# A change to a kernel

A Trainium2 kernel in Tile for eight cores. Each change is traced through the code before it is run; then its result is given, and at the end why.

## The inputs

From the reference program:

~~~python
kernel_name = 'mk_adaln_d1_jaxref_r4_c55e5d'
_drawn_inputs = setup_float32
def setup_float32(seed: int=0):
    np.random.seed(seed)
    _w = jnp.asarray
    def _L0_attn_setup():
        import jax, jax.numpy as jnp
        import numpy as np
        B, T = (4, 512)
        D_MODEL = 256
        N_HEADS = 8
        HEAD_DIM = 64
        KV_LRANK = 64
        def _orthogonalize_per_head(w):
            chunks = w.reshape(N_HEADS, HEAD_DIM, D_MODEL)
            def ns(m):
                A = m @ m.T
                Bm = 1.5 * jnp.eye(HEAD_DIM, dtype=m.dtype) - 0.5 * A
                return Bm @ m
            return jax.vmap(ns)(chunks).reshape(w.shape)
        key = jax.random.key(0)
        ks = jax.random.split(key, 6)
        def lin(k, out_dim, in_dim):
            bound = 1.0 / np.sqrt(in_dim)
            return jax.random.uniform(k, (out_dim, in_dim), jnp.float32, -bound, bound)
        Wq = _orthogonalize_per_head(lin(ks[0], N_HEADS * HEAD_DIM, D_MODEL))
        return {'x': jax.random.normal(ks[1], (B, T, D_MODEL), jnp.float32), 'Wq': Wq, 'Wkv_down': lin(ks[2], KV_LRANK, D_MODEL), 'Wk_up': lin(ks[3], N_HEADS * HEAD_DIM, KV_LRANK), 'Wv_up': lin(ks[4], N_HEADS * HEAD_DIM, KV_LRANK), 'Wo': lin(ks[5], D_MODEL, N_HEADS * HEAD_DIM)}
    _L0_attn_in = _L0_attn_setup()
    def _L0_ffn_setup():
        import jax, jax.numpy as jnp
        import numpy as np
        R = 64
        key = jax.random.key(0)
        k1, k2, k3 = jax.random.split(key, 3)
        B, S, D_IN, D_OUT = (8, 1024, 256, 256)
        x = jax.random.normal(k1, (B, S, D_IN), dtype=jnp.float32)
        weight = jax.random.normal(k2, (D_OUT, D_IN), dtype=jnp.float32) * (1.0 / np.sqrt(D_IN))
        disha = jax.random.normal(k3, (R, D_OUT), dtype=jnp.float32) * 0.01
        return {'x': x, 'weight': weight, 'disha': disha}
    _L0_ffn_in = _L0_ffn_setup()
    _L0_c = _w((lambda *s: np.random.randn(*s).astype(np.float32) * 0.05)(16, 256))
    _L0_wmod = _w((lambda *s: np.random.randn(*s).astype(np.float32) * 0.05)(256, 6 * 256) * 256 ** (-0.5))
    _d = {'L0_attn_x': _L0_attn_in['x'], 'L0_attn_Wq': _L0_attn_in['Wq'], 'L0_attn_Wkv_down': _L0_attn_in['Wkv_down'], 'L0_attn_Wk_up': _L0_attn_in['Wk_up'], 'L0_attn_Wv_up': _L0_attn_in['Wv_up'], 'L0_attn_Wo': _L0_attn_in['Wo'], 'L0_ffn_weight': _L0_ffn_in['weight'], 'L0_ffn_disha': _L0_ffn_in['disha'], 'L0_c': _L0_c, 'L0_wmod': _L0_wmod}
    _x0 = _d['L0_attn_x']
    _d['L0_attn_x'] = jax.random.normal(jax.random.fold_in(jax.random.key(0), 1), (16, 1024, 256), dtype=_x0.dtype)
    del _x0
    return _d
def setup_float32(seed=0):
    import zlib
    import numpy as np
    out = dict(_drawn_inputs(seed))
    spreads = {}
    factors = {'L0_attn_Wq': 8.0,
     'L0_attn_Wkv_down': 8.0,
     'L0_attn_Wk_up': 8.0,
     'L0_attn_Wv_up': 8.0,
     'L0_attn_Wo': 8.0,
     'L0_ffn_weight': 5.997,
     'L0_ffn_disha': 37.496}
    for name, (base, spread) in spreads.items():
        noise = np.random.default_rng([zlib.crc32(name.encode()), seed]).standard_normal(out[name].shape)
        drawn = base * np.exp(spread * noise) if base else spread * noise
        out[name] = jnp.asarray(drawn.astype(out[name].dtype))
    for name, factor in factors.items():
        out[name] = (out[name] * factor).astype(out[name].dtype)
    return out
def setup_inputs():
    return {k: jnp.asarray(v).astype(jnp.bfloat16) for k, v in setup_float32(0).items()}
~~~

## The kernel

This version passes the check below.

~~~python
import concourse.tile as tile
from concourse import bass, mybir
from concourse.libnrt import (
    PhysicalAddress,
    get_dma_mask_from_physical,
    logical_to_physical_core_id,
)
from concourse.masks import make_identity
F32 = mybir.dt.float32
F16 = mybir.dt.float16
BF = mybir.dt.bfloat16
ACT = mybir.ActivationFunctionType
ALU = mybir.AluOpType
AX = mybir.AxisListType
ENG = mybir.EngineType
N_B = 2
EPS = 1e-5
def input_shard_spec():
    eight = ("core_a", "core_b", "hbm")
    return {
        "L0_attn_x": (eight, None, None),
        "L0_c": (eight, None),
    }
def kernel(tc, ins, outs):
    nc = tc.nc
    x = ins["L0_attn_x"]
    out = outs[0]
    with (
        tc.sbuf_pool(name="const", bufs=1) as const,
        tc.sbuf_pool(name="work", bufs=2) as work,
        tc.psum_pool(name="mx", bufs=2) as mxp,
        tc.psum_pool(name="sp", bufs=1) as sp,
        tc.psum_pool(name="acc", bufs=2) as accp,
    ):
        _body(tc, nc, ins, x, out, const, work, mxp, sp, accp)
def _body(tc, nc, ins, x, out, const, work, mxp, sp, accp):
    V, S, G, T = nc.vector, nc.scalar, nc.gpsimd, nc.tensor
    sbank = [sp.tile([128, 512], F32, name=f"sbank{h}") for h in range(2)]
    def ring():
        return mxp.tile([128, 2, 512], F32, tag="mx", name="mx")
    def acc(shape, dt=F32):
        return accp.tile(shape, dt, tag="acc", name="acc")
    warm = const.tile([128, 512], F16, name="warm")
    V.memset(warm[:], 0.0)
    def keep_warm(n, cols=512):
        t = ring()
        for _ in range(n):
            T.matmul(
                t[:, 0, 0:cols], lhsT=warm[:, 0:128], rhs=warm[:, 0:cols],
                start=True, stop=True,
            )
    xs = [const.tile([128, 4, 256], BF, name=f"x_{f}") for f in range(4)]
    def load_x(f, half=None):
        b, qh = divmod(f, 2)
        ts = slice(0, 4) if half is None else slice(half * 2, half * 2 + 2)
        nc.sync.dma_start(
            xs[f][:, ts],
            x[b, qh * 512 : (qh + 1) * 512, :].rearrange("(p t) d -> p t d", t=4)[:, ts],
        )
    cT = const.tile([128, 2, N_B], BF, name="cT")
    with nc.allow_non_contiguous_dma(reason="512 values of c, transposed"):
        for b in range(N_B):
            nc.scalar.dma_start(
                cT[:, :, b], ins["L0_c"][b, :].rearrange("(k p) -> p k", p=128)
            )
    S.preload_act_table_set("natural_log_exp_and_others")
    load_x(0, 0)
    load_x(0, 1)
    load_x(1)
    wmod = const.tile([128, 2, 1536], BF, name="wmod")
    wmod_v = ins["L0_wmod"].rearrange("(k p) n -> p k n", p=128)
    nc.sync.dma_start(wmod[:, :, 0:512], wmod_v[:, :, 0:512])
    wd = const.tile([64, 256], BF, name="wd")
    nc.sync.dma_start(wd[:], ins["L0_attn_Wkv_down"][:, :])
    wq = const.tile([128, 4, 256], BF, name="wq")
    nc.sync.dma_start(wq[:], ins["L0_attn_Wq"].rearrange("(k p) n -> p k n", p=128))
    wk = const.tile([128, 4, 64], BF, name="wk")
    nc.sync.dma_start(wk[:], ins["L0_attn_Wk_up"].rearrange("(k p) n -> p k n", p=128))
    load_x(2)
    load_x(3)
    nc.sync.dma_start(wmod[:, :, 512:1536], wmod_v[:, :, 512:1536])
    wo = const.tile([128, 2, 512], BF, name="wo")
    nc.sync.dma_start(wo[:], ins["L0_attn_Wo"].rearrange("(k p) n -> p k n", p=128))
    wv = const.tile([128, 4, 64], BF, name="wv")
    nc.sync.dma_start(wv[:], ins["L0_attn_Wv_up"].rearrange("(k p) n -> p k n", p=128))
    wf = const.tile([128, 2, 256], BF, name="wf")
    nc.sync.dma_start(wf[:], ins["L0_ffn_weight"].rearrange("(k p) n -> p k n", p=128))
    dish = const.tile([128, 256], BF, name="dish")
    for i in range(2):
        nc.sync.dma_start(dish[i * 64 : (i + 1) * 64, :], ins["L0_ffn_disha"][:, :])
    idf = const.tile([128, 128], F32, name="idf")
    make_identity(nc, idf[:])
    id16 = const.tile([128, 128], F16, name="id16")
    G.tensor_copy(id16[:], idf[:])
    idb = const.tile([128, 128], BF, name="idb")
    G.tensor_copy(idb[:], idf[:])
    ones = const.tile([128, 128], F16, name="ones")
    G.memset(ones[:], 0.0)
    G.memset(ones[0:1, :], 16.0)
    G.memset(ones[64:65, :], 16.0)
    N_M = 2
    mrow = []
    m16 = []
    for i in range(N_M):
        t = const.tile([128, 512], F16, name=f"mrow{i}")
        G.memset(t[:], 0.0)
        mrow.append(t)
        t = const.tile([128, 32], F16, name=f"m16_{i}")
        G.memset(t[:], 0.0)
        m16.append(t)
    def stats(src, mv, k):
        st = work.tile([128, 6], F32, tag="bnst", name="bnst", bufs=4)
        V.bn_stats(st[:], src)
        V.bn_aggr(mv[:, k, :], st[:])
    def rstd_of(mv, rs, ks):
        ln = work.tile([128, 8], F32, tag="lnv", name="lnv")
        S.activation(ln[:, ks], mv[:, ks, 1], ACT.Ln, bias=eps_t[:, 0:1])
        S.activation(rs[:, ks], ln[:, ks], ACT.Exp, scale=-0.5)
    eps_t = const.tile([128, 1], F32, name="eps_t")
    V.memset(eps_t[:], EPS)
    xn = [None, None]
    lnst = {}
    def ln1_alloc(b):
        mv = work.tile([128, 8, 2], F32, tag="mv1", name="mv1")
        rs = work.tile([128, 8], F32, tag="rs1", name="rs1")
        nb = work.tile([128, 8], F32, tag="nb1", name="nb1")
        lnst[b] = mv, rs, nb
    def xn_alloc(b):
        xn[b] = work.tile([128, 8, 256], F16, tag="xn", name="xn", bufs=1)
    bn_ = {}
    def ln1_bn(b, k):
        bn_[(b, k)] = work.tile([128, 6], F32, tag="bnst", name="bnst", bufs=4)
        V.bn_stats(bn_[(b, k)][:], xs[b * 2 + k // 4][:, k % 4, :])
    def ln1_ag(b, k):
        V.bn_aggr(lnst[b][0][:, k, :], bn_[(b, k)][:])
    def ln1_rs(b, half):
        mv, rs, nb = lnst[b]
        rstd_of(mv, rs, slice(half * 4, half * 4 + 4))
    def ln1_nb(b, half):
        mv, rs, nb = lnst[b]
        ks = slice(half * 4, half * 4 + 4)
        V.scalar_tensor_tensor(
            nb[:, ks], mv[:, ks, 0], -1.0, rs[:, ks], ALU.mult, ALU.mult
        )
    def ln1_norm(b, half, on_act, which=(0, 1, 2, 3)):
        mv, rs, nb = lnst[b]
        for i in which:
            k = half * 4 + i
            src = xs[b * 2 + half][:, i, :]
            if i in on_act:
                S.activation(
                    xn[b][:, k, :], src, ACT.Identity,
                    scale=rs[:, k : k + 1], bias=nb[:, k : k + 1],
                )
            else:
                V.tensor_scalar(
                    xn[b][:, k, :], src, mv[:, k, 0:1], rs[:, k : k + 1],
                    ALU.subtract, ALU.mult,
                )
    sil = const.tile([128, 2, N_B], F32, name="sil")
    sil_b = const.tile([128, 3, 2, N_B], BF, name="sil_b")
    modT = const.tile([128, 4, 2, N_B], F32, name="modT")
    gate = const.tile([128, 2, N_B, 256], F32, name="gate")
    sl_ = {}
    def silu_1():
        e = work.tile([128, 2, N_B], F32, tag="ce", name="ce", bufs=1)
        sl_["e"] = e
        V.tensor_scalar_max(e[:], cT[:], -80.0)
        S.activation(e[:], e[:], ACT.Exp, scale=-1.0)
    def silu_2():
        V.tensor_scalar_add(sl_["e"][:], sl_["e"][:], 1.0)
    def silu_3():
        V.reciprocal(sl_["e"][:], sl_["e"][:])
    def silu_4():
        V.tensor_mul(sil[:], cT[:], sl_["e"][:])
    rem = work.tile([128, 2, N_B], F32, tag="crem", name="crem", bufs=1)
    def silu_5():
        V.tensor_copy(sil_b[:, 0], sil[:])
    def silu_6():
        V.tensor_sub(rem[:], sil[:], sil_b[:, 0])
    def silu_7():
        V.tensor_copy(sil_b[:, 1], rem[:])
    def silu_8():
        V.tensor_sub(rem[:], rem[:], sil_b[:, 1])
        V.tensor_copy(sil_b[:, 2], rem[:])
        G.tensor_copy(rep[:], sil_b[:].unsqueeze(4).to_broadcast([128, 3, 2, N_B, 128]))
    rep = work.tile([128, 3, 2, N_B, 128], BF, tag="x1b", name="silrep", bufs=1)
    def modulation_T(js):
        ps = acc([128, 2, 2, N_B])
        for i, j in enumerate(js):
            blk = (0, 1, 3, 4)[j]
            for c in range(2):
                n = 0
                for k in range(2):
                    for s in range(2):
                        T.matmul(
                            ps[:, i, c, :],
                            lhsT=wmod[:, k, blk * 256 + c * 128 : blk * 256 + (c + 1) * 128],
                            rhs=sil_b[:, s, k, :],
                            start=n == 0, stop=n == 3,
                        )
                        n += 1
        for i, j in enumerate(js):
            V.tensor_scalar_add(modT[:, j], ps[:, i], float(j % 2))
    scratch = []
    def gates(b, j):
        ps = acc([128, 256])
        blk = (2, 5)[j]
        n = 0
        for k in range(2):
            for s in range(3):
                T.matmul(
                    ps[:], lhsT=rep[:, s, k, b, :],
                    rhs=wmod[:, k, blk * 256 : (blk + 1) * 256],
                    start=n == 0, stop=n == 5,
                )
                n += 1
        if not scratch:
            scratch.append(work.tile([128, 4, 256], F32, tag="xn", name="scr", bufs=1))
        g = scratch[0][:, j, :]
        S.copy(g, ps[:])
        pos = work.tile([128, 256], F32, tag="oT", name="gpos")
        neg = work.tile([128, 256], F32, tag="oT", name="gneg")
        G.tensor_scalar_max(pos[:], g, 0.25)
        G.tensor_scalar_min(neg[:], g, -0.25)
        G.tensor_scalar(g, g, 0.0, None, ALU.is_ge)
        G.tensor_sub(pos[:], pos[:], neg[:])
        G.tensor_mul(pos[:], pos[:], g)
        G.tensor_add(gate[:, j, b, :], pos[:], neg[:])
    wdT = const.tile([128, 2, 128], F16, name="wdT")
    A = const.tile([128, 2, 4, 2, 64], F16, name="A")
    Bg = [const.tile([128, 4, 256], F16, name=f"Bg{b}") for b in range(N_B)]
    sbrow = [const.tile([128, 256], F32, name=f"sbrow{b}") for b in range(N_B)]
    avg = const.tile([128, 128], F16, name="avg")
    G.memset(avg[:], 1.0 / 256.0)
    W2g = [const.tile([128, 2, 256], F16, name=f"W2g{b}") for b in range(N_B)]
    def weights_q():
        ps = acc([128, 2, 64], BF)
        for k in range(2):
            T.transpose(ps[:, k, :], wd[:, k * 128 : (k + 1) * 128], idb[0:64, 0:64])
        for i in range(2):
            V.tensor_copy(wdT[:, :, i * 64 : (i + 1) * 64], ps[:])
    def weights_A():
        for h in range(2):
            pa = ring()
            for c in range(2):
                for p in range(4):
                    T.matmul(
                        pa[:, h, c * 256 + p * 64 : c * 256 + (p + 1) * 64],
                        lhsT=wq[h * 64 : (h + 1) * 64, p, c * 128 : (c + 1) * 128],
                        rhs=wk[h * 64 : (h + 1) * 64, p, :],
                        start=True, stop=True,
                    )
            src = pa[:, h, :].rearrange("d (c p r) -> d c p r", c=2, p=4)
            if h == 0:
                V.tensor_scalar_mul(A[:, :, :, h, :], src, 0.125)
            else:
                S.mul(A[:, :, :, h, :], src, 0.125)
    woT = const.tile([128, 4, 256], BF, name="woT")
    W2 = const.tile([128, 2, 256], F32, name="W2")
    Bw = {}
    def w_oT(half):
        ps = acc([128, 2, 256], BF)
        for j in range(2):
            for o in range(2):
                T.transpose(
                    ps[:, j, o * 128 : (o + 1) * 128],
                    wo[:, o, (half * 2 + j) * 128 : (half * 2 + j + 1) * 128],
                    idb[:],
                )
        S.copy(woT[:, half * 2 : half * 2 + 2, :], ps[:])
    def w_2():
        ps = acc([128, 2, 256], BF)
        for c in range(2):
            for o in range(2):
                T.transpose(
                    ps[:, c, o * 128 : (o + 1) * 128],
                    wf[:, o, c * 128 : (c + 1) * 128], idb[:],
                )
        S.copy(W2[:], ps[:])
        G.tensor_tensor(
            W2[:], W2[:], dish[:].unsqueeze(1).to_broadcast([128, 2, 256]), ALU.add
        )
    def w_B(half):
        if half == 0:
            Bw[0] = const.tile([128, 4, 256], F16, name="Bw")
        pb = acc([128, 2, 256])
        for j in range(2):
            p = half * 2 + j
            for h in range(2):
                hs = slice(h * 64, (h + 1) * 64)
                T.matmul(
                    pb[hs, j, :],
                    lhsT=wv[hs, p, :], rhs=woT[hs, p, :], start=True, stop=True,
                )
        S.copy(Bw[0][:, half * 2 : half * 2 + 2, :], pb[:])
    def w_Bg(b):
        for half in range(2):
            hs = slice(half * 2, half * 2 + 2)
            G.tensor_tensor(
                Bg[b][:, hs], Bw[0][:, hs],
                gate[:, 0, b, :].unsqueeze(1).to_broadcast([128, 2, 256]), ALU.mult,
            )
    wg_ = {}
    def w_f0(b):
        wg = work.tile([128, 2, 256], F32, tag="x1h", name="wg", bufs=1)
        wg_[b] = wg
        G.tensor_tensor(
            wg[:], W2[:],
            gate[:, 1, b, :].unsqueeze(1).to_broadcast([128, 2, 256]), ALU.mult,
        )
        w16 = work.tile([128, 2, 256], F16, tag="w16", name="w16", bufs=1)
        G.tensor_copy(w16[:], wg[:])
        rep2 = work.tile([128, 2, 128], F16, tag="sbrep", name="sbrep", bufs=1)
        G.tensor_copy(rep2[:], modT[:, 2, :, b].unsqueeze(2).to_broadcast([128, 2, 128]))
        for c in range(2):
            G.tensor_scalar(
                wg[:, c, :], wg[:, c, :], modT[:, 3, c, b : b + 1], None, ALU.mult
            )
        w16c = work.tile([128, 2, 256], F16, tag="w16c", name="w16c", bufs=1)
        G.tensor_copy(w16c[:], wg[:])
        wg_[b] = wg, w16, rep2, w16c
    def w_f1(b):
        wg, w16, rep2, w16c = wg_[b]
        ps = acc([128, 2, 256])
        for c in range(2):
            T.matmul(
                ps[:, 0, :], lhsT=rep2[:, c, :], rhs=w16[:, c, :],
                start=c == 0, stop=c == 1,
            )
        for c in range(2):
            T.matmul(
                ps[:, 1, :], lhsT=avg[:], rhs=w16c[:, c, :], start=c == 0, stop=c == 1
            )
        S.copy(sbrow[b][:], ps[:, 0, :])
        cm = scratch[0][:, 2, :]
        S.copy(cm, ps[:, 1, :])
        G.tensor_tensor(
            W2g[b][:], wg[:], cm.unsqueeze(1).to_broadcast([128, 2, 256]), ALU.subtract
        )
    hT, latd, lat16, latn = {}, {}, {}, {}
    hps = {}
    def hT_mm(b, half, c, ks=(0, 1, 2, 3), first=False):
        if b not in hT:
            hT[b] = work.tile([128, 2, 1024], F16, tag="hT", name="hT")
        if (b, half, c) not in hps:
            if b == 0:
                hps[(b, half, c)] = sbank[c][:].bitcast(F16)[:, 0:512]
            else:
                hps[(b, half, c)] = acc([128, 512], F16)[:]
        for k in ks:
            T.transpose(
                hps[(b, half, c)][:, k * 128 : (k + 1) * 128],
                xn[b][:, half * 4 + k, c * 128 : (c + 1) * 128], id16[:],
            )
    def hT_out(b, half, c, on_dve):
        o = hT[b][:, c, half * 512 : (half + 1) * 512]
        if on_dve:
            V.tensor_scalar(
                o, hps[(b, half, c)], modT[:, 1, c, b : b + 1],
                modT[:, 0, c, b : b + 1], ALU.mult, ALU.add,
            )
        else:
            S.activation(
                o, hps[(b, half, c)], ACT.Identity,
                scale=modT[:, 1, c, b : b + 1], bias=modT[:, 0, c, b : b + 1],
            )
    def prep_hT(b, half):
        for c in range(2):
            hT_mm(b, half, c)
        for c in range(2):
            hT_out(b, half, c, False)
    lf = {}
    lps = {}
    def lat_mm(b, th):
        if th == 0:
            lat16[b] = work.tile([128, 1024], F16, tag="lat16", name="lat16")
            lf[b] = work.tile([128, 1024], F32, tag="x1", name="lf")
        sl = slice(th * 512, (th + 1) * 512)
        lps[(b, th)] = acc([128, 512])
        for c in range(2):
            T.matmul(
                lps[(b, th)][:], lhsT=wdT[:, c, :], rhs=hT[b][:, c, sl],
                start=c == 0, stop=c == 1,
            )
    def lat_out(b, th, on_dve):
        sl = slice(th * 512, (th + 1) * 512)
        if on_dve:
            V.tensor_scalar_mul(lat16[b][:, sl], lps[(b, th)][:], 1.0 / 16.0)
        else:
            S.mul(lat16[b][:, sl], lps[(b, th)][:], 1.0 / 16.0)
    def lat_f(b, th):
        S.copy(lf[b][:, th * 512 : (th + 1) * 512], lps[(b, th)][:])
    def prep_lat(b, th):
        lat_mm(b, th)
        lat_out(b, th, False)
        lat_f(b, th)
    def prep_diff(b):
        d = work.tile([128, 1024], F16, tag="latd", name="latd")
        latd[b] = d
        eff = work.tile([128, 128], F32, tag="eff", name="eff", bufs=1)
        for c in range(8):
            sl = slice(c * 128, (c + 1) * 128)
            if c == 0:
                G.tensor_copy(d[:, sl], lf[b][:, sl])
                G.tensor_copy(eff[:], d[:, sl])
                continue
            G.tensor_sub(d[:, sl], lf[b][:, sl], eff[:])
            if c < 7:
                G.tensor_add(eff[:], eff[:], d[:, sl])
    def prep_latn(b):
        ln = work.tile([128, 8, 65], F16, tag="latn", name="latn")
        latn[b] = ln
        ps = acc([128, 8, 64])
        for k in range(8):
            for c in range(2):
                T.matmul(
                    ps[:, k, :], lhsT=hT[b][:, c, k * 128 : (k + 1) * 128],
                    rhs=wdT[:, c, 0:64], start=c == 0, stop=c == 1,
                )
        G.memset(ln[:, :, 64:65], 1.0)
        S.copy(ln[:, :, 0:64], ps[:])
    units = [(b, qh, p) for b in range(N_B) for qh in range(2) for p in range(4)]
    NU = len(units)
    qT, mp, P, O = {}, {}, {}, {}
    On = {}
    mt = {}
    HS = (slice(0, 64), slice(64, 128))
    def is_half(u):
        return u >= NU - 4
    def half_of(u):
        k = u - (NU - 4)
        return (k % 2) * 2, (k // 2) * 2
    def on_view(u, h):
        b, qh, p = units[u]
        o = On[(b, qh)]
        if is_half(u):
            p0, t0 = half_of(u)
            return o[:, t0 : t0 + 2, p0 * 2 : p0 * 2 + 4, :].rearrange(
                "q t (i h) r -> q h i t r", h=2
            )[:, h]
        return o[:, :, p * 2 + h, :]
    def o_view(u, o):
        if is_half(u):
            return o.rearrange("q (i t) r -> q i t r", i=2)
        return o
    def rc_view(u, r):
        if is_half(u):
            return r.rearrange("q (i t) -> q i t", i=2).unsqueeze(3).to_broadcast(
                [128, 2, 2, 64]
            )
        return r.unsqueeze(2).to_broadcast([128, 4, 64])
    def q_proj(u):
        b, qh, p = units[u]
        ps = acc([128, 512])
        parts = [(p, 0, 512)]
        if is_half(u):
            p0, t0 = half_of(u)
            parts = [(p0, t0 * 128, 256), (p0 + 1, t0 * 128, 256)]
        for i, (pp, q0, n) in enumerate(parts):
            for c in range(2):
                T.matmul(
                    ps[:, i * n : (i + 1) * n],
                    lhsT=A[:, c, pp, :, :].rearrange("d h r -> d (h r)"),
                    rhs=hT[b][:, c, qh * 512 + q0 : qh * 512 + q0 + n],
                    start=c == 0, stop=c == 1,
                )
        q = work.tile([128, 512], F16, tag="qT", name="qT", bufs=8)
        S.copy(q[:], ps[:])
        qT[u] = q
    def max_mm(u, i, h):
        b, qh, p = units[u]
        t, kh = i % 4, i // 4
        if (u, i) not in mt:
            mt[(u, i)] = mxp.tile([128, 2, 512], F32, tag="mx", name="mx")
        T.matmul(
            mt[(u, i)][:, h, :], lhsT=qT[u][HS[h], t * 128 : (t + 1) * 128],
            rhs=lat16[b][HS[h], kh * 512 : (kh + 1) * 512], start=True, stop=True,
        )
    def max_red(u, i):
        t, kh = i % 4, i // 4
        if i == 0:
            mp[u] = work.tile([128, 2, 2, 4], F32, tag="mp", name="mp", bufs=3)
        V.tensor_reduce(mp[u][:, kh, :, t], mt.pop((u, i))[:], AX.X, ALU.max, negate=True)
    def max_out(u):
        m = m16[u % N_M]
        V.tensor_tensor(
            m[:].rearrange("p (t e) -> p e t", e=8)[:, 0:2],
            mp[u][:, 0], mp[u][:, 1], ALU.min,
        )
    def max_rows(u):
        m = m16[u % N_M]
        mT = work.tile([128, 32], F16, tag="mT", name="mT", bufs=3)
        V.transpose(mT[:], m[:])
        for h in range(2):
            nc.sync.dma_start(
                mrow[u % N_M][h * 64 : h * 64 + 1, :].rearrange(
                    "o (n i) -> o n i", n=16
                ),
                mT[:].rearrange("(n e) i -> e n i", e=8)[h],
            )
    def m_add(u, h):
        T.matmul(
            sbank[h][:], lhsT=ones[HS[h], :], rhs=mrow[u % N_M][HS[h], :],
            start=True, stop=False, skip_group_check=True,
        )
    def st_mm(u, c, h):
        b, qh, p = units[u]
        hs = HS[h]
        if c == 0:
            if h == 0:
                P[u] = work.tile([128, 8, 2, 512], F16, tag="P", name="P", bufs=2)
        T.matmul(
            sbank[h][:].rearrange("k (b t i) -> k b t i", b=4, t=4),
            lhsT=latd[b][hs, c * 128 : (c + 1) * 128],
            rhs=qT[u][hs, :].rearrange("r (t b i) -> r b t i", t=4, b=4),
            start=False, stop=True, skip_group_check=True,
        )
    def st_exp(u, c, h):
        S.activation(
            P[u][:, c, h, :].rearrange("k (t b i) -> k b t i", t=4, b=4),
            sbank[h][:].rearrange("k (b t i) -> k b t i", b=4, t=4), ACT.Exp,
        )
    def p_tile(u, ks, c, h, t):
        return P[u][ks, c, h, t * 128 : (t + 1) * 128]
    def av_mm(u, half, ts):
        b, qh, p = units[u]
        if half == 0 and 0 in ts:
            O[u] = [acc([128, 4, 65]) for h in range(2)]
        for t in ts:
            for c in range(8):
                for h in (half, 1 - half):
                    ks = HS[h ^ half]
                    T.matmul(
                        O[u][h][:, t, :], lhsT=p_tile(u, ks, c, h, t),
                        rhs=latn[b][ks, c, :],
                        start=half == 0 and c == 0 and t == 0,
                        stop=half == 1 and c == 7, skip_group_check=True,
                    )
    O_last = []
    def warm_o(n):
        for _ in range(n):
            T.matmul(
                O_last[0][:, 0, 260:512], lhsT=warm[:, 0:128], rhs=warm[:, 0:252],
                start=False, stop=True, skip_group_check=True,
            )
    def av_stream(u, cs):
        b, qh, p = units[u]
        if 0 in cs:
            t = ring()
            O_last.append(t)
            O[u] = [t[:, h, 0:260].rearrange("q (t r) -> q t r", t=4) for h in range(2)]
        for c in cs:
            for h in range(2):
                for t in range(4):
                    T.matmul(
                        O[u][h][:, t, :], lhsT=p_tile(u, slice(0, 128), c, h, t),
                        rhs=latn[b][:, c, :],
                        start=c == 0 and t == 0, stop=c == 7, skip_group_check=True,
                    )
    def av_pair(u, half, cs):
        b, qh, p = units[u]
        if u not in O:
            t = ring()
            O_last.append(t)
            O[u] = [t[:, h, 0:260].rearrange("q (t r) -> q t r", t=4) for h in range(2)]
        for c in cs:
            for t in range(4):
                for h in (1, 0):
                    ks = HS[h ^ half]
                    T.matmul(
                        O[u][h][:, t, :], lhsT=p_tile(u, ks, c, h, t),
                        rhs=latn[b][ks, c, :],
                        start=c == 0 and t == 0 and half == 0, stop=False,
                        skip_group_check=True,
                    )
    of_ = {}
    def o_copy(u, h):
        if h == 0:
            of_[u] = work.tile([128, 2, 4, 65], F32, tag="of", name="of")
        S.copy(of_[u][:, h], O[u][h][:])
    def o_norm(u):
        b, qh, p = units[u]
        if p == 0:
            On[(b, qh)] = work.tile([128, 4, 8, 64], F16, tag="On", name="On")
        rc = work.tile([128, 2, 4], F32, tag="rc", name="rc")
        V.reciprocal(rc[:], of_[u][:, :, :, 64])
        for h in range(2):
            G.tensor_tensor(
                on_view(u, h), o_view(u, of_[u][:, h, :, 0:64]), rc_view(u, rc[:, h]),
                ALU.mult,
            )
    def o_direct(u):
        b, qh, p = units[u]
        rc = work.tile([128, 2, 4], F32, tag="rc", name="rc")
        for h in range(2):
            V.reciprocal(rc[:, h], O[u][h][:, :, 64])
        for h in range(2):
            V.tensor_tensor(
                on_view(u, h), o_view(u, O[u][h][:, :, 0:64]), rc_view(u, rc[:, h]),
                ALU.mult,
            )
    def o_last(u):
        b, qh, p = units[u]
        p0, t0 = half_of(u)
        v = O_last[0][:, :, 0:260].rearrange("q h (i t r) -> q t i h r", i=2, t=2)
        rc = work.tile([128, 2, 2, 2], F32, tag="rc", name="rc")
        for tt in range(2):
            V.reciprocal(rc[:, tt], v[:, tt, :, :, 64])
        for tt in range(2):
            V.tensor_tensor(
                On[(b, qh)][:, t0 + tt, p0 * 2 : p0 * 2 + 4, :].rearrange(
                    "q (i h) r -> q i h r", i=2
                ),
                v[:, tt, :, :, 0:64],
                rc[:, tt].unsqueeze(3).to_broadcast([128, 2, 2, 64]), ALU.mult,
            )
    outsb = {}
    gbuf = [const.tile([128, 7, 4, 256], BF, name=f"gbuf{f}") for f in range(4)]
    oT, x1, x1h, x1b, x1T, mv2, rs2 = {}, {}, {}, {}, {}, {}, {}
    def ph_tr(f, tt, on_dve=False, in_ring=False):
        b, qh = divmod(f, 2)
        if in_ring:
            ps = ring()[:, 0, :].bitcast(F16).rearrange("q (j p i) -> q j p i", j=2, p=4)
        else:
            ps = acc([128, 2, 4, 128], F16)[:]
        for j in range(2):
            for p in range(4):
                T.transpose(
                    ps[:, j, p, :],
                    On[(b, qh)][:, tt * 2 + j, p * 2 : p * 2 + 2, :].rearrange(
                        "q h r -> q (h r)"
                    ),
                    id16[:],
                )
        oT[(f, tt)] = work.tile([128, 2, 4, 128], F16, tag="oT", name="oT")
        if on_dve:
            V.tensor_copy(oT[(f, tt)][:], ps)
            return
        S.copy(oT[(f, tt)][:, 0], ps[:, 0])
        after.append(lambda: V.tensor_copy(oT[(f, tt)][:, 1], ps[:, 1]))
    after = []
    def ph_op(f, t, ps=None, later=False):
        b, qh = divmod(f, 2)
        if t == 0:
            x1h[f] = work.tile([128, 4, 256], F16, tag="x1h", name="x1h", bufs=1)
            x1b[f] = work.tile([128, 4, 256], F32, tag="x1b", name="x1b", bufs=1)
            mv2[f] = work.tile([128, 8, 2], F32, tag="mv2", name="mv2")
            rs2[f] = work.tile([128, 8], F32, tag="rs2", name="rs2")
        po = acc([128, 256])[:] if ps is None else ps
        if not later:
            T.matmul(po, lhsT=idb[:], rhs=xs[f][:, t, :], start=True, stop=False)
        for p in range(4):
            T.matmul(
                po, lhsT=oT[(f, t // 2)][:, t % 2, p, :], rhs=Bg[b][:, p, :],
                start=later and p == 0, stop=p == 3,
            )
        if not later:
            S.copy(x1h[f][:, t, :], po)
            G.tensor_tensor(x1b[f][:, t, :], x1h[f][:, t, :], sbrow[b][:], ALU.add)
    def ph_add(f, t, po):
        b = f // 2
        V.tensor_tensor(x1h[f][:, t, :], po, xs[f][:, t, :], ALU.add)
        G.tensor_tensor(x1b[f][:, t, :], x1h[f][:, t, :], sbrow[b][:], ALU.add)
    def ph_op2(f, ts):
        r = ring()
        for j, t in enumerate(ts):
            ph_op(f, t, r[:, j, 0:256], True)
        for j, t in enumerate(ts):
            ph_add(f, t, r[:, j, 0:256])
    def ph_xt2(f, ts):
        r = ring()
        n = len(ts)
        ps = r[:, 0, :].bitcast(F16).rearrange("q (c i) -> q c i", c=2)[:, :, 0 : n * 128]
        if f not in x1T:
            x1T[f] = work.tile([128, 2, 512], F16, tag="x1T", name="x1T", bufs=1)
        for c in range(2):
            for i, t in enumerate(ts):
                T.transpose(
                    ps[:, c, i * 128 : (i + 1) * 128],
                    x1h[f][:, t, c * 128 : (c + 1) * 128], id16[:],
                )
        V.tensor_copy(x1T[f][:, :, ts[0] * 128 : (ts[-1] + 1) * 128], ps)
    def ph_ff2(f, ts):
        r = ring()
        b = f // 2
        if f not in outsb:
            outsb[f] = (
                xs[0] if f == 3
                else work.tile([128, 4, 256], BF, tag="ob", name="ob", bufs=3)
            )
        for i, t in enumerate(ts):
            pf = r[:, i // 2, (i % 2) * 256 : (i % 2 + 1) * 256]
            for c in range(2):
                T.matmul(
                    pf, lhsT=x1T[f][:, c, t * 128 : (t + 1) * 128],
                    rhs=W2g[b][:, c, :], start=c == 0, stop=c == 1,
                )
        for i, t in enumerate(ts):
            pf = r[:, i // 2, (i % 2) * 256 : (i % 2 + 1) * 256]
            V.scalar_tensor_tensor(
                outsb[f][:, t, :], pf, rs2[f][:, t : t + 1], x1b[f][:, t, :],
                ALU.mult, ALU.add,
            )
    def ph_st(f, ts, split=False):
        for t in ts:
            st = work.tile([128, 6], F32, tag="bnst", name="bnst", bufs=4)
            V.bn_stats(st[:], x1h[f][:, t, :])
            st_[(f, t)] = st
        if split:
            return
        ph_ag(f, ts)
    def ph_ag(f, ts):
        for t in ts:
            V.bn_aggr(mv2[f][:, t, :], st_[(f, t)][:])
    st_ = {}
    def ph_rs(f, tts):
        rstd_of(mv2[f], rs2[f], slice(tts[0] * 2, tts[-1] * 2 + 2))
    def ph_xt(f, tts=(0, 1)):
        n = len(tts)
        ps = acc([128, 2, n * 256], F16)
        for c in range(2):
            for i in range(2 * n):
                T.transpose(
                    ps[:, c, i * 128 : (i + 1) * 128],
                    x1h[f][:, tts[0] * 2 + i, c * 128 : (c + 1) * 128], id16[:],
                )
        if f not in x1T:
            x1T[f] = work.tile([128, 2, 512], F16, tag="x1T", name="x1T", bufs=1)
        cs = slice(tts[0] * 256, tts[0] * 256 + n * 256)
        if n == 1:
            S.copy(x1T[f][:, :, cs], ps[:])
            return
        S.copy(x1T[f][:, 0, cs], ps[:, 0])
        after.append(lambda: V.tensor_copy(x1T[f][:, 1, cs], ps[:, 1]))
    def ph_ff(f, tt):
        b, qh = divmod(f, 2)
        if tt == 0:
            outsb[f] = work.tile([128, 4, 256], BF, tag="ob", name="ob", bufs=3)
        pf = acc([128, 2, 256])
        for j in range(2):
            t = tt * 2 + j
            for c in range(2):
                T.matmul(
                    pf[:, j, :], lhsT=x1T[f][:, c, t * 128 : (t + 1) * 128],
                    rhs=W2g[b][:, c, :], start=c == 0, stop=c == 1,
                )
        for j in range(2):
            t = tt * 2 + j
            V.scalar_tensor_tensor(
                outsb[f][:, t, :], pf[:, j, :], rs2[f][:, t : t + 1], x1b[f][:, t, :],
                ALU.mult, ALU.add,
            )
    L = {}
    def lp_tr():
        ps = acc([128, 2, 2, 128], F16)
        for j in range(2):
            for p in range(2):
                T.transpose(
                    ps[:, j, p, :],
                    On[(1, 1)][:, 2 + j, p * 2 : p * 2 + 2, :].rearrange(
                        "q h r -> q (h r)"
                    ),
                    id16[:],
                )
        oT[(3, 1)] = work.tile([128, 2, 4, 128], F16, tag="oT", name="oT")
        V.tensor_copy(oT[(3, 1)][:, :, 0:2, :], ps[:])
    def lp_op(t, p):
        T.matmul(
            L[t], lhsT=oT[(3, 1)][:, t % 2, p, :],
            rhs=Bg[1][:, p, :], start=False, stop=p == 3, skip_group_check=True,
        )
    def lp_x():
        L[2] = ring()[:, 0, 0:256]
        L[3] = acc([128, 256])[:]
        for t in (2, 3):
            T.matmul(
                L[t], lhsT=idb[:], rhs=xs[3][:, t, :],
                start=True, stop=False, skip_group_check=True,
            )
    def lp_ops():
        for t in (2, 3):
            for p in range(2):
                lp_op(t, p)
    def last_phase(cc):
        f, b, qh = 3, 1, 1
        def tr(t):
            if t == 2:
                ps = acc([128, 2, 128], F16)[:]
            else:
                ps = sbank[1][:].bitcast(F16)[:, 0:256].rearrange(
                    "q (c i) -> q c i", c=2
                )
            for i in range(2):
                T.transpose(
                    ps[:, i, :],
                    On[(b, qh)][:, t, 4 + i * 2 : 6 + i * 2, :].rearrange(
                        "q h r -> q (h r)"
                    ),
                    id16[:],
                )
            (S.copy if t == 3 else V.tensor_copy)(oT[(3, 1)][:, t % 2, 2:4, :], ps)
        def x1(t):
            S.copy(x1h[f][:, t, :], L[t])
            G.tensor_tensor(x1b[f][:, t, :], x1h[f][:, t, :], sbrow[b][:], ALU.add)
        def xt(t):
            ps = sbank[t % 2][:].bitcast(F16)[:, 0:256].rearrange("q (c i) -> q c i", c=2)
            for c in range(2):
                T.transpose(ps[:, c, :], x1h[f][:, t, c * 128 : (c + 1) * 128], id16[:])
            (S.copy if t == 2 else V.tensor_copy)(
                x1T[f][:, :, t * 128 : (t + 1) * 128], ps
            )
        def ff(t):
            pf = acc([128, 256])[:] if t == 2 else ring()[:, 0, 0:256]
            for c in range(2):
                T.matmul(
                    pf, lhsT=x1T[f][:, c, t * 128 : (t + 1) * 128],
                    rhs=W2g[b][:, c, :], start=c == 0, stop=c == 1,
                )
            V.scalar_tensor_tensor(
                outsb[f][:, t, :], pf, rs2[f][:, t : t + 1],
                x1b[f][:, t, :], ALU.mult, ALU.add,
            )
        tr(2)
        tr(3)
        for p in (2, 3):
            lp_op(2, p)
        x1(2)
        for p in (2, 3):
            lp_op(3, p)
        x1(3)
        ph_st(3, (2,))
        ph_st(3, (3,))
        xt(2)
        rstd_of(mv2[f], rs2[f], slice(2, 3))
        xt(3)
        rstd_of(mv2[f], rs2[f], slice(3, 4))
        ff(2)
        exchange(cc, 5, (4,))
        ff(3)
        exchange(cc, 6, (5, 6))
    pieces = [(0, 0, 4), (1, 0, 4), (2, 0, 2), (2, 2, 2), (3, 0, 2), (3, 2, 1), (3, 3, 1)]
    def exchange(cc, send_i, store_is, part=None):
        def logical(arm, r):
            return logical_to_physical_core_id(
                arm.logical - arm.logical % 8 + r,
                arm.node_id_4 if hasattr(arm, "node_id_4") else 0,
                trn_type="TRN2",
            )
        for arm in tc.SwitchCoreId([ENG.Pool, ENG.SP], n=128):
            me = arm.logical % 8
            if me and send_i is not None:
                f, t0, nt = pieces[send_i]
                dst = logical(arm, 0)
                pa = PhysicalAddress.from_phys(dst, node_id=arm.pa.node_id)
                cc.remote_dma(
                    gbuf[f][:, me - 1, t0 : t0 + nt], outsb[f][:, t0 : t0 + nt],
                    remote_sem=cc.sems[send_i], local_sem=cc.sems[len(pieces)], pid=pa.pnc, routing_id=pa.rid,
                    dma_engine_mask=get_dma_mask_from_physical(arm.pa.phys, dst),
                )
                if send_i == len(pieces) - 1:
                    n = bin(get_dma_mask_from_physical(arm.pa.phys, dst)).count("1")
                    cc.wait_inc(
                        cc.sems[len(pieces)], n * len(pieces),
                        acquire_for_writing=[outsb[i][:] for i in range(4)],
                        block_collective=True,
                    )
            if not me:
                if send_i == 0:
                    cc.wait_entry_barrier(synchronizes=[gbuf[0][:]])
                for i in store_is:
                    f, t0, nt = pieces[i]
                    ts = slice(t0, t0 + nt)
                    view = out.rearrange("(r b) (q p t) d -> b q p r t d", b=N_B, q=2, t=4)[
                        f // 2, f % 2
                    ]
                    total = 0
                    for k in range(1, 8):
                        mask = get_dma_mask_from_physical(logical(arm, k), arm.pa.phys)
                        total += bin(mask).count("1")
                    if part == 0:
                        nc.sync.dma_start(view[:, 0, ts], outsb[f][:, ts])
                    if part != 1:
                        cc.wait_inc(cc.sems[i], total, acquire=[gbuf[f][:, :, ts]])
                    lo, hi = (0, 7) if part is None else ((0, 3), (3, 7))[part]
                    if part is None:
                        nc.sync.dma_start(view[:, 0, ts], outsb[f][:, ts])
                    nc.sync.dma_start(
                        view[:, 1 + lo : 1 + hi, ts].rearrange("p r t d -> p r (t d)"),
                        gbuf[f][:, lo:hi, ts].rearrange("p r t d -> p r (t d)"),
                    )
    LAG = 13
    misc = {}
    def at(g, f, *args):
        misc.setdefault(g, []).append((f, args))
    def slot(u, c):
        return LAG + 8 * u + c
    with tc.collective(
        replica_groups=[list(range(8))], shared_outs=[g[:] for g in gbuf],
        sems=len(pieces) + 1,
    ) as cc:
        def startup():
            ln1_alloc(0)
            xn_alloc(0)
            keep_warm(10)
            for k in range(4):
                ln1_bn(0, k)
            silu_1()
            for k in range(4):
                ln1_ag(0, k)
            ln1_rs(0, 0)
            silu_2()
            silu_3()
            silu_4()
            silu_5()
            ln1_nb(0, 0)
            ln1_norm(0, 0, (2, 3), (2, 3))
            silu_6()
            ln1_norm(0, 0, (), (0,))
            silu_7()
            ln1_norm(0, 0, (), (1,))
            weights_q()
            ln1_bn(0, 4)
            ln1_bn(0, 5)
            keep_warm(2)
            for c in range(2):
                hT_mm(0, 0, c, (0, 1))
            modulation_T((0, 1))
            for c in range(2):
                hT_mm(0, 0, c, (2, 3))
            ln1_bn(0, 6)
            hT_out(0, 0, 1, False)
            hT_out(0, 0, 0, True)
            weights_A()
            lat_mm(0, 0)
            ln1_bn(0, 7)
            for k in range(4, 8):
                ln1_ag(0, k)
            ln1_rs(0, 1)
            q_proj(0)
            lat_out(0, 0, True)
            ln1_nb(0, 1)
            ln1_norm(0, 1, (), (0, 1))
            ln1_norm(0, 1, (2, 3), (2, 3))
            ln1_alloc(1)
        def half1(k):
            if k == 0:
                for c in range(2):
                    hT_mm(0, 1, c)
                for c in range(2):
                    hT_out(0, 1, c, False)
                lat_f(0, 0)
            else:
                lat_mm(0, 1)
                lat_out(0, 1, False)
                lat_f(0, 1)
                prep_diff(0)
        def bn1(*ks):
            for k in ks:
                ln1_bn(1, k)
        def ag1(*ks):
            for k in ks:
                ln1_ag(1, k)
        at(0, bn1, 0)
        at(1, half1, 0)
        at(1, ag1, 0)
        at(1, bn1, 1)
        at(2, half1, 1)
        at(2, ag1, 1)
        at(2, bn1, 2)
        at(3, q_proj, 1)
        at(3, prep_latn, 0)
        at(3, ag1, 2)
        at(3, bn1, 3)
        at(4, q_proj, 2)
        at(4, q_proj, 3)
        at(4, ag1, 3)
        at(4, ln1_rs, 1, 0)
        at(4, xn_alloc, 1)
        at(4, bn1, 4, 5)
        at(5, ln1_nb, 1, 0)
        at(5, ln1_norm, 1, 0, (0, 1), (0, 1))
        at(5, ag1, 4, 5)
        at(5, bn1, 6, 7)
        at(6, ag1, 6, 7)
        at(6, ln1_norm, 1, 0, (2, 3), (2, 3))
        at(6, ln1_rs, 1, 1)
        at(7, ln1_nb, 1, 1)
        at(7, silu_8)
        at(8, prep_hT, 1, 0)
        at(8, ln1_norm, 1, 1, (0, 1), (0, 1))
        at(9, ln1_norm, 1, 1, (2, 3), (2, 3))
        at(7, q_proj, 4)
        at(10, prep_lat, 1, 0)
        at(11, prep_hT, 1, 1)
        at(12, prep_lat, 1, 1)
        at(12, prep_diff, 1)
        at(slot(0, 2), prep_latn, 1)
        at(slot(0, 3), q_proj, 5)
        at(slot(0, 4), q_proj, 6)
        at(slot(0, 5), q_proj, 7)
        at(slot(0, 6), gates, 0, 0)
        at(slot(0, 7), gates, 0, 1)
        at(slot(1, 5), w_oT, 0)
        at(slot(1, 6), w_oT, 1)
        at(slot(1, 7), w_2)
        at(slot(1, 7), modulation_T, (2, 3))
        at(slot(2, 5), w_B, 0)
        at(slot(2, 6), w_B, 1)
        at(slot(2, 6), w_Bg, 0)
        at(slot(2, 7), gates, 1, 0)
        at(slot(2, 7), w_f0, 0)
        at(slot(3, 5), gates, 1, 1)
        at(slot(3, 6), w_f1, 0)
        at(slot(3, 6), w_Bg, 1)
        at(slot(3, 7), w_f0, 1)
        at(slot(4, 7), w_f1, 1)
        for u, u0, c0 in zip(
            range(8, NU), (4, 4, 6, 7, 8, 8, 11, 12), (5, 6, 7, 6, 6, 7, 6, 6)
        ):
            at(slot(u0, c0), q_proj, u)
        for f, v, ops, ff in (
            (0, 5, ((5, 7), (6, 5), (6, 6), (6, 6)), ((7, 7), (8, 5))),
            (1, 9, ((9, 7), (10, 5), (10, 6), (10, 7)), ((11, 7), (12, 5))),
        ):
            at(slot(v, 5), ph_tr, f, 0)
            at(slot(v, 6), ph_tr, f, 1)
            for t in range(4):
                at(slot(*ops[t]), ph_op, f, t)
                g = slot(*ops[t]) + 1 + (ops[t] == ops[t - 1])
                at(g, ph_st, f, (t,), True)
                at(g + 1, ph_ag, f, (t,))
            at(slot(v + 2, 2), ph_rs, f, (0, 1))
            at(slot(v + 2, 5), ph_xt, f)
            at(slot(*ff[0]), ph_ff, f, 0)
            at(slot(*ff[1]), ph_ff, f, 1)
            at(slot(*ff[1]), exchange, cc, f, ())
            at(slot(v + 5, 0), exchange, cc, None, (f,), 0)
            at(slot(v + 6, 0), exchange, cc, None, (f,), 1)
        at(slot(13, 5), ph_tr, 2, 0)
        at(slot(13, 6), ph_op, 2, 0)
        at(slot(13, 7), ph_op, 2, 1)
        at(slot(14, 0), ph_st, 2, (0, 1))
        at(slot(14, 3), ph_tr, 2, 1, True, True)
        at(slot(14, 4), ph_op2, 2, (2,))
        at(slot(14, 4), ph_st, 2, (2,))
        at(slot(14, 5), ph_op2, 2, (3,))
        at(slot(14, 5), ph_tr, 3, 0, True)
        at(slot(14, 5), ph_st, 2, (3,))
        at(slot(14, 6), ph_xt2, 2, (0, 1, 2, 3))
        at(slot(14, 6), ph_rs, 2, (0, 1))
        at(slot(14, 7), ph_ff2, 2, (0, 1))
        at(slot(14, 7), exchange, cc, 2, ())
        at(slot(14, 7), ph_ff2, 2, (2, 3))
        at(slot(14, 7), exchange, cc, 3, ())
        at(slot(15, 0), ph_op2, 3, (0, 1))
        at(slot(15, 0), ph_st, 3, (0, 1))
        at(slot(15, 1), ph_xt2, 3, (0, 1))
        at(slot(15, 2), ph_rs, 3, (0,))
        at(slot(15, 5), ph_ff2, 3, (0, 1))
        at(slot(15, 5), exchange, cc, 4, (2, 3))
        at(slot(15, 6), lp_tr)
        at(slot(15, 6), lp_x)
        with tc.manual_schedule(engines={ENG.PE, ENG.Activation, ENG.DVE, ENG.SP}):
            startup()
            for g in range(LAG + NU * 8):
                m = divmod(g, 8) if g < NU * 8 else None
                st = divmod(g - LAG, 8) if g >= LAG else None
                u, c = st or (0, 0)
                if u and c in (1, 2):
                    av_mm(u - 1, 0, (c * 2 - 2, c * 2 - 1))
                if st and c == 0:
                    m_add(u, 0)
                    if m:
                        max_mm(*m, 1)
                    st_mm(u, c, 0)
                    m_add(u, 1)
                    st_exp(u, c, 0)
                    if m:
                        max_mm(*m, 0)
                    st_mm(u, c, 1)
                else:
                    if st:
                        st_mm(u, c, 0)
                    if m:
                        max_mm(*m, 1)
                    if st:
                        st_exp(u, c, 0)
                        if u == NU - 1:
                            av_pair(u, (c - 1) % 2, range(c - 1, max(0, c - 2) - 1, -1))
                        st_mm(u, c, 1)
                    if m:
                        max_mm(*m, 0)
                if m:
                    max_red(*m)
                    if m[1] == 0 and m[0]:
                        max_out(m[0] - 1)
                    if m[1] == 1 and m[0]:
                        max_rows(m[0] - 1)
                    if g == NU * 8 - 1:
                        max_out(NU - 1)
                        max_rows(NU - 1)
                if st:
                    st_exp(u, c, 1)
                if u and c in (3, 4):
                    av_mm(u - 1, 1, (c * 2 - 6, c * 2 - 5))
                    if c == 4 and u < NU - 2:
                        o_copy(u - 1, 0)
                    if c == 4 and u >= NU - 2:
                        o_direct(u - 1)
                if u and c == 5 and u < NU - 2:
                    o_copy(u - 1, 1)
                if u and c == 6 and u < NU - 2:
                    o_norm(u - 1)
                todo = after[:]
                del after[:]
                for f in todo:
                    f()
                for f, args in misc.get(g, ()):
                    f(*args)
            av_stream(NU - 1, (7,))
            av_pair(NU - 1, 1, (6,))
            lp_ops()
            o_last(NU - 1)
            last_phase(cc)
~~~

## The check

Each version is built for the chip and then run in the instruction-level simulator with its race detector on. The run must end, and the outputs must be finite and agree with the reference within bounds. A version can fail by a data race, a semaphore race, a deadlock, NaN or inf, wrong values, a read of memory that it has not written, or a refusal by the build. The simulator fills memory that was never written with NaN and refuses most reads of bytes that still belong to an earlier tile. Tile gives a tile its slot at its first write; tiles of one tag take their slots in the order in which the code first writes them, while other ready work may be reordered; a deadlock over slots is found when the kernel is built.

## Change 1, to the kernel above

~~~diff
--- before.py
+++ after.py
@@ -830,10 +830,11 @@
             lp_op(3, p)
         x1(3)
         ph_st(3, (2,))
-        ph_st(3, (3,))
+        ph_st(3, (3,), True)
         xt(2)
         rstd_of(mv2[f], rs2[f], slice(2, 3))
         xt(3)
+        ph_ag(3, (3,))
         rstd_of(mv2[f], rs2[f], slice(3, 4))
         ff(2)
         exchange(cc, 5, (4,))
@@ -1087,7 +1088,10 @@
                     if st:
                         st_exp(u, c, 0)
                         if u == NU - 1:
-                            av_pair(u, (c - 1) % 2, range(c - 1, max(0, c - 2) - 1, -1))
+                            av_pair(
+                                u, (c - 1) % 2,
+                                range(min(c - 1, 5), max(0, c - 2) - 1, -1),
+                            )
                         st_mm(u, c, 1)
                     if m:
                         max_mm(*m, 0)
@@ -1112,6 +1116,8 @@
                     o_copy(u - 1, 1)
                 if u and c == 6 and u < NU - 2:
                     o_norm(u - 1)
+                if u == NU - 1 and c == 7:
+                    av_stream(u, (6,))
                 todo = after[:]
                 del after[:]
                 for f in todo:
@@ -1119,7 +1125,6 @@
                 for f, args in misc.get(g, ()):
                     f(*args)
             av_stream(NU - 1, (7,))
-            av_pair(NU - 1, 1, (6,))
             lp_ops()
             o_last(NU - 1)
             last_phase(cc)
~~~

### Trace

1. The diff, in order.
 - `ph_st(3, (3,), True)`: tile 3's `bn_aggr` is withheld (tag `bnst`, bufs=4).
 - `ph_ag(3, (3,))` is inserted after `xt(3)`: it writes `mv2[3][:, 3, :]`.
 - `av_pair` in unit 15: the range's first value becomes `min(c - 1, 5)`.
 - New `av_stream(u, (6,))` at u=15, c=7: it writes the two `O_last` banks (a `mx` tile) and reads `P[15]` and `latn[1]`.
 - The trailing `av_pair(NU - 1, 1, (6,))` is removed.

2. Statistics split. With `split` true, `ph_st` runs `V.bn_stats(st[:], x1h[f][:, t, :])`, stores `st_[(3, 3)]` and returns. The later `ph_ag` reads that key, so the name exists. Could the slot of `st` be recycled first? After tile 3's allocation, `xt(2)`, `rstd_of` and `xt(3)` allocate nothing with tag `bnst`, and four slots exist. The data stays intact.

3. Does any reader reach `mv[:, 3, 1]` before the aggregation? The first `rstd_of` uses `slice(2, 3)`, aggregated by `ph_st(3, (2,))`, which is not split. The second uses `slice(3, 4)` and now follows `ph_ag` in the code. `ff(3)` reads `rs2` column 3 after that. Each read has its writer ahead of it, and Tile adds the DVE-to-ACT semaphore. The Trainium skill's Vector page warns that the DRAIN alone does not make a same-engine read-after-write safe; here `bn_aggr` reading `st` is a tracked tile dependency, with a copy also standing between.

4. Could the new DVE order form a cycle? DVE now runs bn_stats(2), bn_aggr(2), bn_stats(3), the copy of `xt(3)`, then bn_aggr(3). The copy needs the PE transposes of `xt(3)`, which need ACT's `x1(3)` and the earlier release of `sbank[1]` by ACT's copy in `tr(3)`. Both ACT instructions precede Ln of column 3, the one that waits on bn_aggr(3). ACT's Ln and Exp of column 2 need only bn_aggr(2). PE does not wait on bn_aggr(3) before the transposes. Every edge points backward in program order; no loop.

5. Coverage of the chunks, run by hand for unit 15.
 - c=1: half 0, `range(0, -1, -1)` gives 0.
 - c=2: half 1, chunks 1, 0.
 - c=3: half 0, chunks 2, 1. c=4: half 1, chunks 3, 2. c=5: half 0, chunks 4, 3.
 - c=6: half 1, `range(5, 3, -1)` gives 5, 4.
 - c=7: half 0, `range(min(6, 5), 4, -1)` gives 5 alone; before it gave 6, 5.
 
 Chunks 0 to 5 therefore get both halves. Each half pairs h with rows `HS[h ^ half]`, so two halves make 128 rows for each head. Chunk 6 formerly got half 0 at c=7 and half 1 at the end; now both come from `slice(0, 128)` in `av_stream(u, (6,))`. Chunk 7 comes from `av_stream(NU - 1, (7,))`. Each of eight chunks is summed once.

6. Does the new `av_stream` restart the sum or take another ring tile? `if 0 in cs` is false for (6,), so `O[15]` stays the tile from c=1. `start=c == 0 and t == 0` is false for c=6, so no bits are cleared. The t=0 start in chunk 0 of each bank is untouched, and t=1..3 then overwrite clear bits before accumulating. Output `[128, 4, 65]` takes 260 of a bank's 512 fp32 columns; head 0 and head 1 lie in different banks.

7. Are the operands of chunk 6 written? `st_exp(15, 6, 0)` and `st_exp(15, 6, 1)` run in the previous trip, g=139; the new call is at g=140, the last of `range(141)`. `latn[1]` dates from slot (0, 2), including its ones column. K=128 with an fp16 stationary operand matches the chunk 7 call.

8. Row tiles meeting in one bank. The TensorE collision on the Trainium skill's PSUM page concerns different row tiles writing one bank at once. At c=7, chunk 5 half 0 uses rows 64-127 for h=1 and 0-63 for h=0, in different banks. The following full-height matmuls occupy all four row groups, so no disjoint row tile runs beside them. Removing the last `av_pair` takes away a switch back to half-height tiles, leaving fewer such meetings.

9. Tail. The final writes to `O_last` are now chunk 7 with `stop=True`; `o_last` reads after them through Tile's dependency. `lp_ops` writes `L[2]` and `L[3]`, separate live tiles. The removed call carried no allocation and no wait needed elsewhere; ring order is unchanged.

10. Forecast: the riskiest access is the full-height chunk 6 accumulation into `O_last`; it closes on `range(min(c - 1, 5), ...)` dropping exactly chunk 6 and on `start` being false. No fault was found, so the version should pass.

Verdict before the run: it passes the check (chance of passing: 96 in 100).

### Result

The version failed with a data race.

~~~text
concourse.bass_interp.WorkerRaceCondition: Worker process crashed during simulation: 2 (exit code 1), 3 (exit code 1), 4 (exit code 1), 5 (exit code 1), 6 (exit code 1), 7 (exit code 1), 8 (exit code 1)
Worker 2 raised bass_rust.PsumBankConflict: PSUM bank conflict (core 1): PE WRITE(mx_4772) and the earlier PE WRITE(mx_4772) both use PSUM bank 3, partitions 0-31, and nothing orders them: the earlier instruction is PE instruction #5904 and engine PE is only synchronized with PE instructions through #5874. PSUM collision: two Tensor Engine matmuls from different row tiles (stationary operands at SBUF partitions 0 and 64, tiling mode 64x128) write the same PSUM bank quadrant (partitions 0-127 and 0-127) without ordering. The PE array runs different row tiles of one tiling mode concurrently; on  [cut]
Prior Instruction I-5206 :  PE Matmult out=[dt.float32@mx_4772_set+707:[[1024, 128], [1, 65]]] in=[dt.float16@latn_587_set+260:[[520, 64], [1, 65]], dt.float16@P_4690_set+4992:[[8192, 64], [1, 128]]] start_tensor_calc=False stop_tensor_calc=False tile_size=(64, 128) tile_position=(0, 0) ldweights=False  layer=timed_kernel
Current Instruction I-5223 :  PE Matmult out=[dt.float32@mx_4772_set+512:[[1024, 128], [1, 65]]] in=[dt.float16@latn_587_set+33605:[[520, 64], [1, 65]], dt.float16@P_4690_set+529920:[[8192, 64], [1, 128]]] start_tensor_calc=False stop_tensor_calc=False tile_size=(64, 128) tile_position=(64, 0) ldweights=False  layer=timed_kernel
Prior Instruction Traceback:
File "kernel.py", line 35, in kernel
_body(tc, nc, ins, x, out, const, work, mxp, sp, accp)
File "kernel.py", line 1091, in _body
av_pair(
File "kernel.py", line 571, in av_pair
T.matmul(
~~~

## Trying a fix

The message names two PE writes to h=1 of `O_last`, bank 3. I-5206 is chunk 4, t=3, half 1, rows 0-63, issued at c=6. I-5223 is chunk 5, t=0, half 0, rows 64-127, issued at c=7. Formerly each trip's `av_pair` began at chunk c-1. Its h=1 read waited for `st_exp(15, c-1, 1)`, which waited for `st_mm(15, c-1, 1)`, issued after the previous trip's pairs. `min(c - 1, 5)` removed that link: chunk 5 was already waited for at c=6, and `st_mm(15, 7, 0)` carries order likely only through `st_mm(15, 6, 0)`, #5874. The message's end is cut. A repair must make PE wait for `st_exp(15, 6, 1)` before chunk 5's second half. Moving the full-height chunk 6 call ahead does so and retains it; trips 1 to 6 still begin with their newest chunk.

~~~diff
--- before.py
+++ after.py
@@ -1089,4 +1089,6 @@
                         st_exp(u, c, 0)
                         if u == NU - 1:
+                            if c == 7:
+                                av_stream(u, (6,))
                             av_pair(
                                 u, (c - 1) % 2,
@@ -1117,6 +1119,4 @@
                 if u and c == 6 and u < NU - 2:
                     o_norm(u - 1)
-                if u == NU - 1 and c == 7:
-                    av_stream(u, (6,))
                 todo = after[:]
                 del after[:]
~~~

Chunk 6's h=1 matmuls now wait for its exponential before chunk 5 switches row tiles, so every pair of c=6 is ordered first. Coverage and start flags stay the same, and no tile is added. The remaining risk is full-height matmuls beside half-height ones in one bank. The passing kernel already had chunk 7 followed directly by half-height chunk 6; the opposite switch for head 0 is less certain, but the message speaks of row tiles in one mode. Chance of passing: 89 in 100.

The patched version passed the check.

The run confirms that chunk 6 issued ahead of chunk 5 removes the reported conflict; the patched version was not run on a chip. The patch cures the fault through a real wait. The try's "must" is too strong: a PE wait for any other work that is ordered after the c=6 pairs, such as the copy in `lp_tr`, would order them as well. It gives up the late place of chunk 6: `st_mm(15, 7, 1)` now comes behind those reads. The statistics hunks ran only together with the rest, so nothing tested them alone.

## Why change 1 failed

The rule is in the message and on the Trainium skill's PSUM page: two row tiles of one tiling mode must not write one bank's same 32-partition quadrant at once, and TensorE queue order does not keep them apart. Before the change the newest chunk's operand protected these lines, since its exponential waits for a score matmul issued after the previous `av_pair`.

Chip harm is unclear: the full-height `lp_tr` and `lp_x` matmuls lie between the two half-height calls.

The trace in hindsight. Step 8 went wrong. It cited the row-tile rule but compared half-height matmuls only inside the c=7 call: "chunk 5 half 0 uses rows 64-127 for h=1 and 0-63 for h=0, in different banks." Inside one call each bank keeps one row tile; the switch comes between calls. Step 5 had already listed c=6 as half 1 and c=7 as half 0. The closing "leaving fewer such meetings" of step 8 counted switches of row tile and not the waits that order them; the change left the switch at c=7 without its wait.

Step 5 also recorded "before it gave 6, 5" without asking which wait chunk 6 brought. Tracing `p_tile` for chunk 5 to `st_exp(15, 5, 1)` would have shown a wait older than the c=6 pair.

Step 9 looked for waits only in the removed trailing call, not in the chunk dropped from c=7. Step 10 then took double counting of chunk 6 as the riskiest point. `range(min(c - 1, 5), ...)` does close that risk, but the same line opens the row-tile conflict, so "No fault was found" was wrong. The statistics split of steps 2 to 4 was not the fault, and the patched version keeps it.

To carry over. When a change drops or reorders chunks in half-height matmuls that alternate row tiles on one PSUM bank and quadrant, check which wait, an operand's or another, or which explicit drain orders the first matmul after each switch behind the earlier row tile's writes, since TensorE queue order does not order different row tiles of one tiling mode.
